# A change to a kernel

A Trainium2 kernel in Tile for eight cores. Each change is traced through the code before it is run; then its result is given, and at the end why.

## The inputs

From the reference program:

~~~python
kernel_name = 'mk_flamingo_gated_d1_seqx_r4_0e3946'
~~~

The reference program's inputs, by name, type and shape, before any split over the cores:

~~~text
x: bfloat16 [4, 512, 512]
ctx_2048: bfloat16 [4, 512, 512]
g_xattn: bfloat16 [1]
g_ffn: bfloat16 [1]
L0_ffn_gate_w: bfloat16 [16, 512]
L0_ffn_gate_b: bfloat16 [16]
L0_ffn_w1: bfloat16 [16, 352, 512]
L0_ffn_b1: bfloat16 [16, 352]
L0_ffn_w2: bfloat16 [16, 512, 352]
L0_ffn_b2: bfloat16 [16, 512]
L0_ffn_w3: bfloat16 [16, 352, 512]
L0_ffn_b3: bfloat16 [16, 352]
L0_ffn_ws1: bfloat16 [704, 512]
L0_ffn_bs1: bfloat16 [704]
L0_ffn_ws2: bfloat16 [512, 704]
L0_ffn_bs2: bfloat16 [512]
L0_ffn_ws3: bfloat16 [704, 512]
L0_ffn_bs3: bfloat16 [704]
~~~

## The kernel

This version passes the check below.

~~~python
import math
import concourse.bass as bass
from concourse import mybir
from concourse.masks import make_identity
A = mybir.AluOpType
F = mybir.ActivationFunctionType
X = mybir.AxisListType.X
BF = mybir.dt.bfloat16
F32 = mybir.dt.float32
U32 = mybir.dt.uint32
GROUPS = [list(range(8))]
CORES = ("core_a", "core_b", "hbm")
VELT = float(2**20 + 1)
SUBN = float(1.5 * 2**14)
def input_shard_spec():
    return {
        "x": (("core_a", "core_b"), "hbm", None),
        "ctx_2048": (("core_a", "core_b"), None, None),
        "L0_ffn_w1": (CORES, None, None),
        "L0_ffn_w2": (CORES, None, None),
        "L0_ffn_w3": (CORES, None, None),
        "L0_ffn_b1": (CORES, None),
        "L0_ffn_b3": (CORES, None),
    }
def body(nc, tc, ins, env):
    P, W, H, U, PS, bank = (env[n] for n in ("P", "W", "H", "U", "PS", "bank"))
    xs, cs, gt, gw, gb, b2e, br, wr, raw2 = (env[n] for n in ("xs", "cs", "gt", "gw", "gb", "b2e", "br", "wr", "raw2"))
    ident, ones16, iota16, cst, rstd, out, NT = (env[n] for n in ("ident", "ones16", "iota16", "cst", "rstd", "out", "NT"))
    def ks(k):
        return slice(128 * k, 128 * k + 128)
    x1 = P.tile([128, 2, 512], F32, name="x1")
    xT = P.tile([128, 2, 2, 4, 64], BF, name="xT")
    XT = [[P.tile([128, 8, 4, 64], BF, name="XT%d%d" % (t, i)) for i in range(2)] for t in range(2)]
    CB = [P.tile([128, 8, 2, 128], BF, name="CB%d" % t) for t in range(2)]
    gT = P.tile([128, 4, 16], BF, name="gT")
    biasT = P.tile([128, 16], F32, name="biasT")
    wq = P.tile([128, 4, 512], BF, name="wq")
    WT = P.tile([128, 8, 2, 4, 128], BF, name="WT")
    W2 = P.tile([128, 8, 512], BF, name="W2")
    tg = P.tile([128, 2], F32, name="tg")
    T = {}
    def x_stats(tt, center=True):
        s6 = W.tile([128, 6], F32, tag="s6", name="s6")
        nc.vector.bn_stats(s6[:], xs[:, tt, :])
        mv = P.tile([128, 2], F32, name="mvx%d" % tt)
        nc.vector.bn_aggr(mv[:], s6[:])
        ng = P.tile([128, 1], F32, name="ng%d" % tt)
        nc.vector.tensor_scalar(ng[:], mv[:, 0:1], -1.0, None, A.mult)
        T["rs", tt], T["ng", tt] = rstd(mv, "x%d" % tt), ng
        if center:
            x_center(tt)
    def x_center(tt):
        ng = T["ng", tt]
        xc = T["xc", tt] = P.tile([128, 512], F32, name="xc%d" % tt)
        nc.scalar.activation(xc[:], xs[:, tt, :], F.Identity, bias=ng[:, 0:1])
    def x_amax(tt):
        a4 = T["a4", tt] = P.tile([128, 4], F32, name="a4_%d" % tt)
        nc.vector.tensor_reduce(a4[:], T["xc", tt][:].rearrange("p (k d) -> p k d", d=128), X, A.max,
                                apply_absolute_value=True)
    def x_floor(tt):
        dq = T["dq", tt] = P.tile([128, 4], F32, name="dq%d" % tt)
        nc.vector.tensor_scalar(dq[:], T["a4", tt][:], T["rs", tt][:, 0:1], 1e-4, A.mult, A.max)
    def x_scales(tt):
        rs, dq = T["rs", tt], T["dq", tt]
        nc.vector.tensor_scalar(dq[:], dq[:], 1.0 / 448.0, None, A.mult)
        s4 = T["s4", tt] = P.tile([128, 4], F32, name="s4_%d" % tt)
        nc.vector.reciprocal(s4[:], dq[:])
        nc.vector.tensor_scalar(s4[:], s4[:], rs[:, 0:1], None, A.mult)
    def x_v(tt):
        v = T["vx", tt] = P.tile([128, 512], F32, name="vx%d" % tt)
        for k in range(4):
            nc.scalar.activation(v[:, ks(k)], T["xc", tt][:, ks(k)], F.Copy, scale=T["s4", tt][:, k:k + 1])
    def rnd1(v, key):
        d = T["d", key] = H.tile([128, 512], F32, tag="d", name="d")
        nc.vector.scalar_tensor_tensor(d[:], v[:], VELT, v[:], A.mult, A.subtract)
    def rnd2(v, key):
        q = T["q", key] = P.tile([128, 512], BF, name="q" + key)
        nc.vector.scalar_tensor_tensor(q[:], v[:], VELT, T["d", key][:], A.mult, A.subtract)
    def rnd3(key):
        q = T["q", key]
        nc.vector.tensor_scalar(q[:], q[:], SUBN, SUBN, A.add, A.subtract)
        return q
    def round_fp8(v, key):
        rnd1(v, key)
        rnd2(v, key)
        return rnd3(key)
    def x_deq(tt):
        q = rnd3("x%d" % tt)
        q2 = T["q2", tt] = P.tile([128, 512], BF, name="q2x%d" % tt)
        dq = T["dq", tt]
        if tt == 0:
            for k in range(4):
                nc.scalar.activation(q2[:, ks(k)], q[:, ks(k)], F.Copy, scale=dq[:, k:k + 1])
        else:
            nc.gpsimd.tensor_tensor(q2[:].rearrange("p (k d) -> p k d", d=128),
                                    q[:].rearrange("p (k d) -> p k d", d=128),
                                    dq[:].unsqueeze(2).to_broadcast([128, 4, 128]), A.mult)
    def x_turn_mm(tt):
        pt = T["xt", tt] = bank("b", BF)
        for k in range(4):
            nc.tensor.transpose(pt[:, ks(k)], T["q2", tt][:, ks(k)], ident[:])
    def x_turn_evac(tt):
        xqt = T["xq", tt] = P.tile([128, 512], BF, name="xqt%d" % tt)
        nc.scalar.activation(xqt[:], T["xt", tt][:, 0:512], F.Copy)
    def x_turn(tt):
        x_turn_mm(tt)
        x_turn_evac(tt)
    def up_weights(j, act=True, tag="a"):
        m = 64 if j == 7 else 128
        pt = bank(tag, BF)
        pv = pt[:].rearrange("p (w k h) -> p w k h", w=2, k=4)
        for w, nm in enumerate(("w1", "w3")):
            raw = wr[nm][0]
            for k in range(4):
                nc.tensor.transpose(pv[:, w, k, 0:m], raw[0:m, j, ks(k)], ident[0:m, 0:m])
        T["wt", j] = pv
        if act:
            up_evac(j)
    def up_evac(j, act=True):
        m = 64 if j == 7 else 128
        if act:
            nc.scalar.activation(WT[:, j, :, :, 0:m], T["wt", j][:, :, :, 0:m], F.Copy)
        else:
            nc.vector.tensor_copy(WT[:, j, :, :, 0:m], T["wt", j][:, :, :, 0:m])
    def down_weights(j, tag="b"):
        pt = T["w2", j] = bank(tag, BF)
        for i in range(2):
            c0 = 128 * (j + i)
            m = min(128, 960 - c0)
            for k in range(4):
                nc.tensor.transpose(pt[0:m, 512 * i + 128 * k:512 * i + 128 * k + 128],
                                    raw2[:, k, c0:c0 + m], ident[:])
    def down_evac(j):
        pt = T["w2", j]
        if j == 6:
            nc.vector.tensor_copy(W2[:, 6, :], pt[:, 0:512])
            nc.vector.tensor_copy(W2[0:64, 7, :], pt[0:64, 512:1024])
        else:
            nc.vector.tensor_copy(W2[:, j:j + 2, :].rearrange("p j d -> p (j d)"), pt[:])
    def att_mm(tt, nbs):
        pa = bank("b")
        T["pa", tt, min(nbs) // 2] = pa
        for nb in nbs:
            for k in range(4):
                nc.tensor.matmul(pa[:, ks(nb % 2)], T["xq", tt][:, ks(k)], wq[:, k, ks(nb)],
                                 start=(k == 0), stop=(k == 3), skip_group_check=True)
    def att_x1(tt, i):
        sl = slice(256 * i, 256 * i + 256)
        if i == 0:
            T["s12", tt] = P.tile([128, 2, 6], F32, name="s12_%d" % tt)
        nc.vector.scalar_tensor_tensor(x1[:, tt, sl], T["pa", tt, i][:, 0:256], tg[:, 0:1], xs[:, tt, sl], A.mult, A.add)
        nc.vector.bn_stats(T["s12", tt][:, i, :], x1[:, tt, sl])
    def ln2(tt):
        mv = T["mv2", tt] = P.tile([128, 2], F32, name="mvy%d" % tt)
        nc.vector.bn_aggr(mv[:], T["s12", tt][:].rearrange("p n s -> p (n s)"))
        if tt == 0:
            rs = T["rs2", tt] = P.tile([128, 1], F32, name="rsy0")
            nc.scalar.activation(rs[:], mv[:, 1:2], F.Ln, bias=cst[:, 0:1])
            nc.scalar.activation(rs[:], rs[:], F.Exp, scale=-0.5)
        else:
            T["rs2", tt] = rstd(mv, "y%d" % tt)
    def ln2_x(tt, i):
        if i == 0:
            T["xn", tt] = P.tile([128, 512], BF, name="xn%d" % tt)
        hf = slice(256 * i, 256 * i + 256)
        nc.vector.tensor_scalar(T["xn", tt][:, hf], x1[:, tt, hf], T["mv2", tt][:, 0:1], T["rs2", tt][:, 0:1],
                                A.subtract, A.mult)
    def ln2_turn(tt, i):
        pt = bank("b", BF)
        for k in range(2):
            nc.tensor.transpose(pt[:, ks(k)], T["xn", tt][:, ks(2 * i + k)], ident[:])
        pv = pt[:, 0:256].rearrange("p (k c n) -> p c k n", k=2, c=2)
        for c in range(2):
            o = xT[:, tt, c, 2 * i:2 * i + 2, :]
            if i == 0:
                nc.scalar.activation(o, pv[:, c, :, :], F.Copy)
            else:
                nc.vector.tensor_copy(o, pv[:, c, :, :])
    def gather(tt):
        for c in range(2):
            dst = XT[tt][c]
            with tc.collective(replica_groups=GROUPS, shared_outs=[dst[:]], sems=1, stream="ag%d%d" % (tt, c)) as cc:
                (recv,) = cc.sems
                inc = cc.remote_dma_broadcast_einops(dst[:].rearrange("p r k n -> p r (k n)"),
                                                     xT[:, tt, c, :, :].rearrange("p k n -> p (k n)"),
                                                     remote_sem=recv, repeat="R p f -> S p R f")
                cc.wait_inc(recv, inc, acquire=[dst[:]])
    def logits(tt):
        pl = T["pl", tt] = bank("b")
        for c in range(2):
            for k in range(4):
                nc.tensor.matmul(pl[64 * c:64 * c + 64, 0:16], xT[:, tt, c, k, :], gT[:, k, :],
                                 start=(k == 0), stop=(k == 3))
        nm = P.tile([128, 1], F32, name="nm%d" % tt)
        nc.vector.tensor_reduce(nm[:], pl[:, 0:16], X, A.max, negate=True)
        ex = T["ex", tt] = P.tile([128, 16], F32, name="ex%d" % tt)
        sm = T["sm", tt] = P.tile([128, 1], F32, name="sm%d" % tt)
        if tt == 0:
            nc.scalar.activation(ex[:], pl[:, 0:16], F.Exp, bias=nm[:, 0:1], accum_out=sm[:])
        else:
            lg = P.tile([128, 16], F32, name="lg%d" % tt)
            nc.vector.tensor_scalar(lg[:], pl[:, 0:16], nm[:, 0:1], None, A.add)
            nc.gpsimd.tensor_tensor(ex[:], cst[:, 2:18], lg[:], A.pow)
    def choose_a(tt):
        ex, sm = T["ex", tt], T["sm", tt]
        if tt == 1:
            nc.vector.tensor_reduce(sm[:], ex[:], X, A.add)
        rc = W.tile([128, 1], F32, tag="rc", name="rc")
        nc.vector.reciprocal(rc[:], sm[:])
        bi = W.tile([128, 16], F32, tag="bi", name="bi")
        nc.vector.scalar_tensor_tensor(bi[:], ex[:], rc[:, 0:1], gb[:], A.mult, A.add)
        m8 = W.tile([128, 8], F32, tag="m8", name="m8")
        nc.vector.max(m8[:], bi[:])
        T["m8", tt], T["bi", tt], T["rc", tt] = m8, bi, rc
    def choose_b(tt):
        ex, m8, bi, rc = T["ex", tt], T["m8", tt], T["bi", tt], T["rc", tt]
        i8 = W.tile([128, 8], U32, tag="i8", name="i8")
        nc.vector.max_index(i8[:], m8[:], bi[:])
        f8 = W.tile([128, 8], F32, tag="f8", name="f8")
        nc.vector.tensor_copy(f8[:], i8[:])
        oh = W.tile([128, 16, 6], F32, tag="oh", name="oh")
        nc.vector.tensor_tensor(oh[:], iota16[:].unsqueeze(2).to_broadcast([128, 16, 6]),
                                f8[:, 0:6].unsqueeze(1).to_broadcast([128, 16, 6]), A.is_equal)
        mk = W.tile([128, 16], F32, tag="mk", name="mk")
        nc.vector.tensor_reduce(mk[:], oh[:], X, A.add)
        cb = T["cb", tt] = P.tile([128, 17], BF, name="cb%d" % tt)
        nc.vector.memset(cb[:, 16:17], 1.0)
        nc.vector.scalar_tensor_tensor(cb[:, 0:16], ex[:], rc[:, 0:1], mk[:], A.mult, A.mult)
    def spread(tt):
        cb = T["cb", tt]
        cbr = P.tile([128, 16, 128], BF, name="cbr%d" % tt)
        for g in range(4):
            pc = bank("b")
            for e in range(4):
                nc.tensor.matmul(pc[:, ks(e)], cb[:, 4 * g + e:4 * g + e + 1].to_broadcast([128, 128]), ident[:],
                                 start=True, stop=True, skip_group_check=True)
            o = cbr[:, 4 * g:4 * g + 4, :].rearrange("p e n -> p (e n)")
            if g % 2 == 0:
                nc.scalar.activation(o, pc[:], F.Copy)
            else:
                nc.vector.tensor_copy(o, pc[:])
        with tc.collective(replica_groups=GROUPS, shared_outs=[CB[tt][:]], sems=1, stream="aa%d" % tt) as cc:
            (recv,) = cc.sems
            inc = cc.remote_dma_broadcast_einops(
                CB[tt][:].rearrange("p r e n -> p r (e n)"),
                cbr[:].rearrange("p (s e) n -> p s (e n)", e=2),
                remote_sem=recv, rearrange="R p S f -> S p R f")
            cc.wait_inc(recv, inc, acquire=[CB[tt][:]])
    def cb_turn(tt):
        pct = bank("b", BF)
        nc.tensor.transpose(pct[0:17, 0:128], T["cb", tt][:], ident[:])
        ct = T["ct", tt] = P.tile([17, 128], BF, name="ct%d" % tt)
        nc.vector.tensor_copy(ct[:], pct[0:17, 0:128])
    x_stats(0)
    am = P.tile([128, 16], BF, name="am")
    def c_amax(i):
        nc.vector.tensor_reduce(am[:, 8 * i:8 * i + 8],
                                cs[:, 2 * i:2 * i + 2, :].rearrange("p n (k d) -> p (n k) d", d=128),
                                X, A.max, apply_absolute_value=True)
    c_amax(0)
    x_amax(0)
    x_floor(0)
    c_amax(1)
    pcs = []
    for nb in range(3):
        pt = bank("b", BF)
        for k in range(4):
            nc.tensor.transpose(pt[:, ks(k)], cs[:, nb, ks(k)], ident[:])
        pcs.append(pt)
    up_weights(0)
    up_weights(1)
    pam = bank("a", BF)
    nc.tensor.transpose(pam[0:16, 0:128], am[:], ident[:])
    x_scales(0)
    mx16 = P.tile([16, 1], F32, name="mx16")
    nc.vector.tensor_reduce(mx16[:], pam[0:16, 0:128], X, A.max)
    dg = P.tile([16, 16], BF, name="dg")
    nc.vector.tensor_scalar(dg[:], ident[0:16, 0:16], mx16[:, 0:1], None, A.mult)
    pbm = bank("a")
    nc.tensor.matmul(pbm[:, 0:16], ones16[:], dg[:], start=True, stop=True)
    nc.scalar.activation(tg[:], gt[:], F.Exp, scale=2.0)
    x_v(0)
    dqw = P.tile([128, 16], F32, name="dqw")
    nc.vector.tensor_scalar(dqw[:], pbm[:, 0:16], 1e-6, 1.0 / 448.0, A.max, A.mult)
    sqw = P.tile([128, 16], F32, name="sqw")
    nc.vector.reciprocal(sqw[:], dqw[:])
    sqk = P.tile([128, 4], F32, name="sqk")
    nc.vector.tensor_scalar(sqk[:], sqw[:, 12:16], VELT, None, A.mult)
    c3 = cs[:, 3, :].rearrange("p (k d) -> p k d", d=128)
    pv = P.tile([128, 4, 128], F32, name="pv")
    pk = P.tile([128, 4, 128], F32, name="pk")
    pq = P.tile([128, 4, 128], BF, name="pq")
    nc.gpsimd.tensor_tensor(pv[:], c3, sqw[:, 12:16].unsqueeze(2).to_broadcast([128, 4, 128]), A.mult)
    nc.gpsimd.tensor_tensor(pk[:], c3, sqk[:].unsqueeze(2).to_broadcast([128, 4, 128]), A.mult)
    nc.gpsimd.tensor_tensor(pv[:], pk[:], pv[:], A.subtract)
    nc.gpsimd.tensor_tensor(pq[:], pk[:], pv[:], A.subtract)
    vc = {}
    def c_v(nb):
        vc[nb] = P.tile([128, 512], F32, name="vc%d" % nb)
        for k in range(4):
            nc.scalar.activation(vc[nb][:, ks(k)], pcs[nb][:, ks(k)], F.Copy,
                                 scale=sqw[:, 4 * nb + k:4 * nb + k + 1])
    def c_deq(nb, src, act):
        for k in range(4):
            sc = dqw[:, 4 * nb + k:4 * nb + k + 1]
            if act:
                nc.scalar.activation(wq[:, k, ks(nb)], src[:, ks(k)], F.Copy, scale=sc)
            else:
                nc.vector.tensor_scalar(wq[:, k, ks(nb)], src[:, ks(k)], sc, None, A.mult)
    c_v(0)
    c_v(1)
    c_v(2)
    rnd1(T["vx", 0], "x0")
    nc.vector.tensor_scalar(tg[:], tg[:], 1.0, None, A.add)
    nc.vector.reciprocal(tg[:], tg[:])
    nc.vector.tensor_scalar(tg[:], tg[:], -2.0, 1.0, A.mult, A.add)
    rnd2(T["vx", 0], "x0")
    x_deq(0)
    up_weights(2, None)
    x_turn_mm(0)
    up_weights(3, None)
    rnd1(vc[0], "c0")
    rnd1(vc[1], "c1")
    rnd2(vc[0], "c0")
    rnd2(vc[1], "c1")
    rnd3("c0")
    c_deq(0, T["q", "c0"], True)
    nc.vector.tensor_scalar(pq[:], pq[:], SUBN, SUBN, A.add, A.subtract)
    pt3 = bank("b", BF)
    for k in range(4):
        nc.tensor.transpose(pt3[:, ks(k)], pq[:, k, :], ident[:])
    rnd1(vc[2], "c2")
    rnd3("c1")
    nc.gpsimd.tensor_tensor(wq[:, :, ks(1)], T["q", "c1"][:].rearrange("p (k d) -> p k d", d=128),
                            dqw[:, 4:8].unsqueeze(2).to_broadcast([128, 4, 128]), A.mult)
    x_turn_evac(0)
    c_deq(3, pt3, True)
    rnd2(vc[2], "c2")
    rnd3("c2")
    c_deq(2, T["q", "c2"], False)
    pg = bank("b", BF)
    for k in range(4):
        nc.tensor.transpose(pg[:, 16 * k:16 * k + 16], gw[:, ks(k)], ident[0:16, 0:16])
    up_evac(2)
    att_mm(0, (0, 1))
    att_x1(0, 0)
    att_mm(0, (3, 2))
    att_x1(0, 1)
    up_evac(3)
    up_weights(4, None)
    up_weights(5, None)
    ln2(0)
    up_evac(4)
    nc.vector.tensor_copy(gT[:].rearrange("p k e -> p (k e)"), pg[:, 0:64])
    x_stats(1, False)
    down_weights(0, "a")
    down_weights(2, "a")
    down_weights(4, "b")
    ln2_x(0, 0)
    ln2_x(0, 1)
    ln2_turn(0, 0)
    ln2_turn(0, 1)
    gather(0)
    up_evac(5)
    logits(0)
    nc.scalar.preload_act_table_set("silu_and_others")
    pbt = bank("a", BF)
    nc.tensor.transpose(pbt[:, 0:16], br[:], ident[0:16, 0:16])
    down_evac(0)
    choose_a(0)
    down_evac(2)
    choose_b(0)
    nc.vector.tensor_copy(biasT[:], pbt[:, 0:16])
    up_weights(6, None, "b")
    down_weights(6, "b")
    down_evac(4)
    x_center(1)
    hl = P.tile([128, 2, 256], BF, name="hl")
    def loc(p, m):
        return p[0:m, 0:256].rearrange("p (t c n) -> p t c n", t=2, c=2)
    def local_up(j):
        m = 64 if j == 7 else 128
        p1, p3 = bank("a"), bank("a")
        for k in range(4):
            nc.tensor.matmul(loc(p1, m), WT[:, j, 0, k, 0:m], xT[:, :, :, k, :], start=(k == 0), stop=(k == 3))
        for k in range(4):
            nc.tensor.matmul(loc(p3, m), WT[:, j, 1, k, 0:m], xT[:, :, :, k, :], start=(k == 0), stop=(k == 3))
        s = H.tile([128, 512], BF, tag="s", name="s")
        nc.scalar.activation(s[0:m, 0:256], p1[0:m, 0:256], F.Silu, bias=biasT[0:m, j:j + 1])
        nc.vector.scalar_tensor_tensor(hl[0:m, j - 6, :], p3[0:m, 0:256], biasT[0:m, 8 + j:9 + j],
                                       s[0:m, 0:256], A.add, A.mult)
    def local_down(tt):
        pz = bank("b")
        sl = ks(tt)
        nc.tensor.matmul(pz[:], T["ct", tt][:], b2e[:], start=True, stop=False)
        nc.tensor.matmul(pz[:], hl[:, 0, sl], W2[:, 6, :], start=False, stop=False)
        nc.tensor.matmul(pz[:], hl[0:64, 1, sl], W2[0:64, 7, :], start=False, stop=True)
        nc.vector.scalar_tensor_tensor(x1[:, tt, :], pz[:], tg[:, 1:2], x1[:, tt, :], A.mult, A.add)
    og = P.tile([128, 2, 8, 512], BF, name="og")
    fo = P.tile([128, 2, 512], BF, name="fo")
    blocks = [(0, 0, 64), (0, 64, 64), (1, 0, 64), (1, 64, 48), (1, 112, 16)]
    last = len(blocks) - 1
    def r3(ap, nt):
        return ap.rearrange("p (r t) -> p r t", t=nt)
    def up(blk, j):
        tt, off, nt = blocks[blk]
        n = 8 * nt
        p1, p3 = bank("a"), bank("a")
        for k in range(4):
            nc.tensor.matmul(r3(p1[:, 0:n], nt), WT[:, j, 0, k, :], XT[tt][off // 64][:, :, k, off % 64:off % 64 + nt],
                             start=(k == 0), stop=(k == 3))
        for k in range(4):
            nc.tensor.matmul(r3(p3[:, 0:n], nt), WT[:, j, 1, k, :], XT[tt][off // 64][:, :, k, off % 64:off % 64 + nt],
                             start=(k == 0), stop=(k == 3))
        s = H.tile([128, 512], BF, tag="s", name="s")
        nc.scalar.activation(s[:, 0:n], p1[:, 0:n], F.Silu, bias=biasT[:, j:j + 1])
        u = U.tile([128, 512], BF, tag="u", name="u")
        nc.vector.scalar_tensor_tensor(u[:, 0:n], p3[:, 0:n], biasT[:, 8 + j:9 + j], s[:, 0:n], A.add, A.mult)
        return u
    def weigh(blk, j, u):
        tt, off, nt = blocks[blk]
        n = 8 * nt
        h = W.tile([128, 512], BF, tag="h%d" % j, name="h%d" % j)
        if j in (0, 1):
            parts = ((0, 128, 0),)
        elif j == 2:
            parts = ((0, 96, 0), (96, 128, 1))
        elif j in (3, 4):
            parts = ((0, 128, 1),)
        else:
            parts = ((0, 64, 1), (64, 128, None))
        for a, b, e in parts:
            if e is None:
                nc.vector.tensor_copy(h[a:b, 0:n], u[a:b, 0:n])
            else:
                nc.vector.tensor_tensor(r3(h[a:b, 0:n], nt), r3(u[a:b, 0:n], nt),
                                        CB[tt][a:b, :, e, off:off + nt], A.mult)
        return h
    def down(blk, hs):
        tt, off, nt = blocks[blk]
        n = 8 * nt
        ya = [bank("b") for _ in range(4)]
        for j in range(NT):
            for k in range(4):
                nc.tensor.matmul(ya[k][:, 0:n], W2[:, j, ks(k)], hs[j][:, 0:n],
                                 start=(j == 0), stop=(j == NT - 1))
        yb = (W.tile([128, 8, 4, nt], BF, tag="yb", name="yb") if nt == 64
              else P.tile([128, 8, 4, nt], BF, name="yb%d" % blk))
        for k in range(4):
            if k % 2 == 0:
                nc.scalar.activation(yb[:, :, k, :], r3(ya[k][:, 0:n], nt), F.Copy)
            else:
                nc.vector.tensor_copy(yb[:, :, k, :], r3(ya[k][:, 0:n], nt))
        rs = T["rs", "y", blk] = P.tile([128, 4, nt], BF, name="rs%d" % blk)
        with tc.collective(replica_groups=GROUPS, shared_outs=[rs[:]], shared_ins=[yb[:]], sems=1,
                           stream="rs%d" % (blk % 2)) as cc:
            (recv,) = cc.sems
            inc = cc.remote_dma_broadcast_einops(
                rs[:].rearrange("p k t -> p (k t)"), yb[:].rearrange("p s k t -> p s (k t)"),
                remote_sem=recv, reduce="R p S f -> S p f", op=A.add)
            cc.wait_inc(recv, inc, acquire=[rs[:]], acquire_for_writing=[yb[:]])
    x1b = P.tile([16, 512], F32, name="x1b")
    def finish(blk):
        tt, off, nt = blocks[blk]
        rs = T["rs", "y", blk]
        pt = bank("a", BF)
        p0 = 0 if blk == last else off
        rows = slice(p0, p0 + nt)
        if blk == last:
            f = P.tile([16, 512], BF, name="fl")
            o = P.tile([16, 8, 512], BF, name="ol")
            fv, ov, xv = f[:], o[:], x1b[:]
        else:
            fv, ov, xv = fo[rows, tt, :], og[rows, tt, :, :], x1[rows, tt, :]
        for k in range(4):
            nc.tensor.transpose(pt[rows, ks(k)], rs[:, k, :], ident[:])
        nc.vector.scalar_tensor_tensor(fv, pt[rows, 0:512], tg[rows, 1:2], xv, A.mult, A.add)
        with tc.collective(replica_groups=GROUPS, shared_outs=[ov], sems=1, stream="og%d" % (blk % 2)) as cc:
            (recv,) = cc.sems
            inc = cc.remote_dma_broadcast_einops(ov, fv, remote_sem=recv, repeat="R p f -> S p R f")
            cc.wait_inc(recv, inc, acquire=[ov])
        nc.sync.dma_start(out=out[128 * tt + off:128 * tt + off + nt, :, :], in_=ov)
    def attention1():
        for i in range(2):
            pa = T["pa", 1, i] = bank("b")
            for k in range(4):
                nc.tensor.matmul(pa[:, 0:256], T["xq", 1][:, ks(k)], wq[:, k, 256 * i:256 * i + 256],
                                 start=(k == 0), stop=(k == 3))
        att_x1(1, 0)
        att_x1(1, 1)
    def normed1():
        ln2_x(1, 0)
        ln2_x(1, 1)
    def turned1():
        ln2_turn(1, 0)
        ln2_turn(1, 1)
        gather(1)
    def rounded1():
        rnd1(T["vx", 1], "x1")
        rnd2(T["vx", 1], "x1")
    def finish_weights():
        up_evac(6, False)
        up_weights(7, None, "b")
    fill = {
        (0, 0): lambda: (finish_weights(), down_evac(6)), (0, 1): lambda: (spread(0), x_amax(1), x_floor(1), cb_turn(0)),
        (0, 2): lambda: (x_scales(1), up_evac(7, False)), (0, 3): lambda: x_v(1),
        (0, 4): rounded1, (0, 5): lambda: x_deq(1),
        (1, 0): lambda: x_turn(1), (1, 1): attention1, (1, 2): lambda: ln2(1), (1, 3): normed1, (1, 4): turned1,
        (1, 5): lambda: logits(1),
        (2, 0): lambda: choose_a(1), (2, 1): lambda: choose_b(1), (2, 2): lambda: spread(1),
        (2, 3): lambda: cb_turn(1), (2, 4): lambda: local_up(6), (2, 5): lambda: local_up(7),
        (3, 0): lambda: (local_down(0), local_down(1), nc.sync.dma_start(out=x1b[:], in_=x1[112:128, 1, :])),
        (3, 1): lambda: finish(0), (3, 2): lambda: finish(1), (3, 5): lambda: finish(2),
    }
    for blk in range(len(blocks)):
        us, hs = [], []
        lag = {0: 4, 2: 5}.get(blk, 1)
        for j in range(NT):
            us.append(up(blk, j))
            if j >= lag:
                hs.append(weigh(blk, j - lag, us[j - lag]))
            if (blk, j) in fill:
                fill[blk, j]()
        for j in range(NT - lag, NT):
            hs.append(weigh(blk, j, us[j]))
        down(blk, hs)
    finish(3)
    finish(4)
def kernel(tc, ins, outs):
    nc = tc.nc
    x, ctx = ins["x"], ins["ctx_2048"]
    out = outs[0][:, :, :].flatten().rearrange("(r s d) -> s r d", r=8, d=512)
    NT = 6
    with tc.sbuf_pool(name="big", bufs=1) as P, tc.sbuf_pool(name="work", bufs=2) as W, \
            tc.sbuf_pool(name="hbuf", bufs=3) as H, tc.sbuf_pool(name="ubuf", bufs=8) as U, tc.psum_pool(name="ps", bufs=4) as PS:
        def bank(tag, dt=F32):
            return PS.tile([128, 512 if dt == F32 else 1024], dt, tag=tag, name=tag)
        nc.scalar.preload_act_table_set("natural_log_exp_and_others")
        xs = P.tile([128, 2, 512], BF, name="xs")
        xr = x[:, :, :].flatten().rearrange("(t p d) -> p t d", p=128, d=512)
        cs = P.tile([128, 4, 512], BF, name="cs")
        cr = ctx[:, :, :].flatten().rearrange("(n p d) -> p n d", p=128, d=512)
        nc.sync.dma_start(out=xs[:, 0, :], in_=xr[:, 0, :])
        for i in range(2):
            nc.sync.dma_start(out=cs[:, 2 * i:2 * i + 2, :], in_=cr[:, 2 * i:2 * i + 2, :])
        wr = {}
        for nm, sh in (("w1", "ws1"), ("w3", "ws3")):
            raw = P.tile([128, 8, 512], BF, name="raw" + nm)
            flat = ins["L0_ffn_" + nm][:, :, :].flatten().rearrange("(h d) -> h d", d=512)
            wr[nm] = (raw, flat, ins["L0_ffn_" + sh])
        def load_up(a, b):
            for nm in ("w1", "w3"):
                raw, flat, shd = wr[nm]
                nc.sync.dma_start(out=raw[:, a:b, :],
                                  in_=flat[128 * a:128 * b, :].rearrange("(j p) d -> p j d", p=128))
        load_up(0, 1)
        load_up(1, 2)
        gt = P.tile([128, 2], BF, name="gt")
        nc.sync.dma_start(out=gt[:, 0:1], in_=ins["g_xattn"][:].partition_broadcast(128))
        nc.sync.dma_start(out=gt[:, 1:2], in_=ins["g_ffn"][:].partition_broadcast(128))
        gw = P.tile([16, 512], BF, name="gw")
        nc.sync.dma_start(out=gw[:], in_=ins["L0_ffn_gate_w"][:, :])
        gb = P.tile([128, 16], BF, name="gb")
        nc.sync.dma_start(out=gb[:], in_=ins["L0_ffn_gate_b"][:].partition_broadcast(128))
        nc.sync.dma_start(out=xs[:, 1, :], in_=xr[:, 1, :])
        load_up(2, 5)
        pid = nc.sync.partition_id()
        for nm in ("w1", "w3"):
            raw, flat, shd = wr[nm]
            nc.sync.dma_start(out=raw[0:64, 5, :], in_=flat[640:704, :])
            nc.sync.dma_start(out=raw[64:128, 5, :], in_=shd[bass.ds(pid * 64, 64), :])
        br = P.tile([16, 128], BF, name="br")
        nc.gpsimd.memset(br[:], 0.0)
        for i, (nm, sh) in enumerate((("b1", "bs1"), ("b3", "bs3"))):
            bfl = ins["L0_ffn_" + nm][:, :].flatten()
            bsh = ins["L0_ffn_" + sh]
            nc.sync.dma_start(out=br[8 * i:8 * i + 5, :], in_=bfl[0:640].rearrange("(j p) -> j p", p=128))
            nc.sync.dma_start(out=br[8 * i + 5:8 * i + 6, 0:64], in_=bfl[640:704].unsqueeze(0))
            nc.sync.dma_start(out=br[8 * i + 5:8 * i + 6, 64:128], in_=bsh[bass.ds(pid * 64, 64)].unsqueeze(0))
            nc.sync.dma_start(out=br[8 * i + 6:8 * i + 7, :], in_=bsh[512:640].unsqueeze(0))
            nc.sync.dma_start(out=br[8 * i + 7:8 * i + 8, 0:64], in_=bsh[640:704].unsqueeze(0))
        raw2 = P.tile([128, 4, 960], BF, name="raw2")
        w2, ws2 = ins["L0_ffn_w2"], ins["L0_ffn_ws2"]
        for e in range(2):
            nc.sync.dma_start(out=raw2[:, :, 352 * e:352 * e + 352],
                              in_=w2[e, :, :].rearrange("(k p) h -> p k h", p=128))
        w2v = ws2[:, :].rearrange("(k p) h -> p k h", p=128)
        nc.sync.dma_start(out=raw2[:, :, 704:768], in_=w2v[:, :, bass.ds(pid * 64, 64)])
        for nm in ("w1", "w3"):
            raw, flat, shd = wr[nm]
            nc.sync.dma_start(out=raw[:, 6, :], in_=shd[512:640, :])
            nc.sync.dma_start(out=raw[0:64, 7, :], in_=shd[640:704, :])
        nc.sync.dma_start(out=raw2[:, :, 768:960], in_=w2v[:, :, 512:704])
        b2e = P.tile([17, 512], BF, name="b2e")
        nc.sync.dma_start(out=b2e[0:16, :], in_=ins["L0_ffn_b2"][:, :])
        nc.sync.dma_start(out=b2e[16:17, :], in_=ins["L0_ffn_bs2"][:].unsqueeze(0))
        ident = P.tile([128, 128], BF, name="ident")
        make_identity(nc, ident[:])
        ones16 = P.tile([16, 128], BF, name="ones16")
        nc.vector.memset(ones16[:], 1.0)
        iota16 = P.tile([128, 16], F32, name="iota16")
        nc.gpsimd.iota(iota16[:], pattern=[[1, 16]], base=0, channel_multiplier=0,
                       allow_small_or_imprecise_dtypes=True)
        cst = P.tile([128, 18], F32, name="cst")
        nc.gpsimd.memset(cst[:, 0:1], 1e-5)
        nc.gpsimd.memset(cst[:, 1:2], -0.5)
        nc.gpsimd.memset(cst[:, 2:18], math.e)
        def rstd(mv, key):
            rs = P.tile([128, 1], F32, name="rs" + key)
            nc.vector.tensor_scalar(rs[:], mv[:, 1:2], 1e-5, None, A.add)
            nc.gpsimd.tensor_tensor(rs[:], rs[:], cst[:, 1:2], A.pow)
            return rs
        xq = {}
        order = tc.manual_schedule(engines={mybir.EngineType.PE, mybir.EngineType.Activation, mybir.EngineType.DVE})
        with order:
            body(nc, tc, ins, locals())
~~~

## The check

Each version is built for the chip and then run in the instruction-level simulator with its race detector on. The run must end, and the outputs must be finite and agree with the reference within bounds. A version can fail by a data race, a semaphore race, a deadlock, NaN or inf, wrong values, a read of memory that it has not written, or a refusal by the build. The simulator fills memory that was never written with NaN and refuses most reads of bytes that still belong to an earlier tile. Tile gives a tile its slot at its first write; tiles of one tag take their slots in the order in which the code first writes them, while other ready work may be reordered; a deadlock over slots is found when the kernel is built. The race detector takes semaphore waits and drains, with what follows from them, as order. Queue order serves between TensorE's matmuls and transposes, except in the row-tile case below; on another engine it does not order a compute instruction's write after an earlier compute instruction's read, whatever the distance. It also counts as data races, when nothing orders them, two engines on one PSUM bank and 32-partition quadrant, reads included; two matmuls from different row tiles of one tiling mode into one bank and quadrant; and two Pool instructions in which different Q7 cores both read or both write the same 16 partitions, the cores being counted from each operand's start partition. A wait on an engine's compute instruction covers its earlier compute instructions. Most reads of SBUF or PSUM bytes last written under another tensor's name are refused, padding included.

## Change 1, to the kernel above

~~~diff
--- before.py
+++ after.py
@@ -24,24 +24,27 @@
     }
 def body(nc, tc, ins, env):
     P, W, H, U, PS, bank = (env[n] for n in ("P", "W", "H", "U", "PS", "bank"))
-    xs, cs, gt, gw, gb, b2e, br, wr, raw2 = (env[n] for n in ("xs", "cs", "gt", "gw", "gb", "b2e", "br", "wr", "raw2"))
+    xs, cs, gt, gw, gb, br, wr, raw2 = (env[n] for n in ("xs", "cs", "gt", "gw", "gb", "br", "wr", "raw2"))
+    W2, D, pid = (env[n] for n in ("W2", "D", "pid"))
     ident, ones16, iota16, cst, rstd, out, NT = (env[n] for n in ("ident", "ones16", "iota16", "cst", "rstd", "out", "NT"))
     def ks(k):
         return slice(128 * k, 128 * k + 128)
     x1 = P.tile([128, 2, 512], F32, name="x1")
     xT = P.tile([128, 2, 2, 4, 64], BF, name="xT")
     XT = [[P.tile([128, 8, 4, 64], BF, name="XT%d%d" % (t, i)) for i in range(2)] for t in range(2)]
-    CB = [P.tile([128, 8, 2, 128], BF, name="CB%d" % t) for t in range(2)]
+    CB = [P.tile([128, 2, 8, 128], BF, name="CB%d" % t) for t in range(2)]
+    hl = P.tile([128, 2, 256], BF, name="hl")
     gT = P.tile([128, 4, 16], BF, name="gT")
     biasT = P.tile([128, 16], F32, name="biasT")
     wq = P.tile([128, 4, 512], BF, name="wq")
     WT = P.tile([128, 8, 2, 4, 128], BF, name="WT")
-    W2 = P.tile([128, 8, 512], BF, name="W2")
     tg = P.tile([128, 2], F32, name="tg")
     T = {}
+    def x_bn(tt):
+        s6 = T["s6", tt] = P.tile([128, 6], F32, name="s6_%d" % tt)
+        nc.vector.bn_stats(s6[:], xs[:, tt, :])
     def x_stats(tt, center=True):
-        s6 = W.tile([128, 6], F32, tag="s6", name="s6")
-        nc.vector.bn_stats(s6[:], xs[:, tt, :])
+        s6 = T["s6", tt]
         mv = P.tile([128, 2], F32, name="mvx%d" % tt)
         nc.vector.bn_aggr(mv[:], s6[:])
         ng = P.tile([128, 1], F32, name="ng%d" % tt)
@@ -227,30 +230,21 @@
         nc.vector.memset(cb[:, 16:17], 1.0)
         nc.vector.scalar_tensor_tensor(cb[:, 0:16], ex[:], rc[:, 0:1], mk[:], A.mult, A.mult)
     def spread(tt):
-        cb = T["cb", tt]
-        cbr = P.tile([128, 16, 128], BF, name="cbr%d" % tt)
-        for g in range(4):
-            pc = bank("b")
-            for e in range(4):
-                nc.tensor.matmul(pc[:, ks(e)], cb[:, 4 * g + e:4 * g + e + 1].to_broadcast([128, 128]), ident[:],
-                                 start=True, stop=True, skip_group_check=True)
-            o = cbr[:, 4 * g:4 * g + 4, :].rearrange("p e n -> p (e n)")
-            if g % 2 == 0:
-                nc.scalar.activation(o, pc[:], F.Copy)
-            else:
-                nc.vector.tensor_copy(o, pc[:])
-        with tc.collective(replica_groups=GROUPS, shared_outs=[CB[tt][:]], sems=1, stream="aa%d" % tt) as cc:
+        pct = bank("b", BF)
+        nc.tensor.transpose(pct[64:81, 0:128], T["cb", tt][:], ident[:])
+        ct = hl[64:81, 1, ks(tt)]
+        nc.vector.tensor_copy(ct, pct[64:81, 0:128])
+        call = P.tile([128, 8, 128], BF, name="call%d" % tt)
+        with tc.collective(replica_groups=GROUPS, shared_outs=[call[64:80, :, :]], sems=1, stream="aa%d" % tt) as cc:
             (recv,) = cc.sems
-            inc = cc.remote_dma_broadcast_einops(
-                CB[tt][:].rearrange("p r e n -> p r (e n)"),
-                cbr[:].rearrange("p (s e) n -> p s (e n)", e=2),
-                remote_sem=recv, rearrange="R p S f -> S p R f")
-            cc.wait_inc(recv, inc, acquire=[CB[tt][:]])
-    def cb_turn(tt):
-        pct = bank("b", BF)
-        nc.tensor.transpose(pct[0:17, 0:128], T["cb", tt][:], ident[:])
-        ct = T["ct", tt] = P.tile([17, 128], BF, name="ct%d" % tt)
-        nc.vector.tensor_copy(ct[:], pct[0:17, 0:128])
+            inc = cc.remote_dma_broadcast_einops(call[64:80, :, :], hl[64:80, 1, ks(tt)],
+                                                 remote_sem=recv, repeat="R p f -> S p R f")
+            cc.wait_inc(recv, inc, acquire=[call[64:80, :, :]])
+        cd = D.tile([16, 1024], BF, name="cd%d" % tt)
+        nc.sync.dma_start(out=cd[:, :], in_=call[64:80, :, :].rearrange("p r n -> p (r n)"))
+        nc.sync.dma_start(out=CB[tt][:].rearrange("p e r n -> p (e r n)"),
+                          in_=cd[:, :].flatten()[bass.ds(pid * 2048, 2048)].partition_broadcast(128))
+    x_bn(0)
     x_stats(0)
     am = P.tile([128, 16], BF, name="am")
     def c_amax(i):
@@ -352,7 +346,7 @@
     ln2(0)
     up_evac(4)
     nc.vector.tensor_copy(gT[:].rearrange("p k e -> p (k e)"), pg[:, 0:64])
-    x_stats(1, False)
+    x_bn(1)
     down_weights(0, "a")
     down_weights(2, "a")
     down_weights(4, "b")
@@ -366,16 +360,17 @@
     nc.scalar.preload_act_table_set("silu_and_others")
     pbt = bank("a", BF)
     nc.tensor.transpose(pbt[:, 0:16], br[:], ident[0:16, 0:16])
+    x_stats(1, False)
+    choose_a(0)
     down_evac(0)
-    choose_a(0)
-    down_evac(2)
     choose_b(0)
     nc.vector.tensor_copy(biasT[:], pbt[:, 0:16])
+    down_evac(2)
     up_weights(6, None, "b")
     down_weights(6, "b")
-    down_evac(4)
+    spread(0)
+    up_weights(7, None, "b")
     x_center(1)
-    hl = P.tile([128, 2, 256], BF, name="hl")
     def loc(p, m):
         return p[0:m, 0:256].rearrange("p (t c n) -> p t c n", t=2, c=2)
     def local_up(j):
@@ -392,9 +387,8 @@
     def local_down(tt):
         pz = bank("b")
         sl = ks(tt)
-        nc.tensor.matmul(pz[:], T["ct", tt][:], b2e[:], start=True, stop=False)
-        nc.tensor.matmul(pz[:], hl[:, 0, sl], W2[:, 6, :], start=False, stop=False)
-        nc.tensor.matmul(pz[:], hl[0:64, 1, sl], W2[0:64, 7, :], start=False, stop=True)
+        nc.tensor.matmul(pz[:], hl[:, 0, sl], W2[:, 6, :], start=True, stop=False)
+        nc.tensor.matmul(pz[:], hl[0:81, 1, sl], W2[0:81, 7, :], start=False, stop=True)
         nc.vector.scalar_tensor_tensor(x1[:, tt, :], pz[:], tg[:, 1:2], x1[:, tt, :], A.mult, A.add)
     og = P.tile([128, 2, 8, 512], BF, name="og")
     fo = P.tile([128, 2, 512], BF, name="fo")
@@ -434,7 +428,7 @@
                 nc.vector.tensor_copy(h[a:b, 0:n], u[a:b, 0:n])
             else:
                 nc.vector.tensor_tensor(r3(h[a:b, 0:n], nt), r3(u[a:b, 0:n], nt),
-                                        CB[tt][a:b, :, e, off:off + nt], A.mult)
+                                        CB[tt][a:b, e, :, off:off + nt], A.mult)
         return h
     def down(blk, hs):
         tt, off, nt = blocks[blk]
@@ -498,23 +492,18 @@
     def rounded1():
         rnd1(T["vx", 1], "x1")
         rnd2(T["vx", 1], "x1")
-    def finish_weights():
-        up_evac(6, False)
-        up_weights(7, None, "b")
     fill = {
-        (0, 0): lambda: (finish_weights(), down_evac(6)), (0, 1): lambda: (spread(0), x_amax(1), x_floor(1), cb_turn(0)),
-        (0, 2): lambda: (x_scales(1), up_evac(7, False)), (0, 3): lambda: x_v(1),
-        (0, 4): rounded1, (0, 5): lambda: x_deq(1),
-        (1, 0): lambda: x_turn(1), (1, 1): attention1, (1, 2): lambda: ln2(1), (1, 3): normed1, (1, 4): turned1,
-        (1, 5): lambda: logits(1),
-        (2, 0): lambda: choose_a(1), (2, 1): lambda: choose_b(1), (2, 2): lambda: spread(1),
-        (2, 3): lambda: cb_turn(1), (2, 4): lambda: local_up(6), (2, 5): lambda: local_up(7),
+        (0, 0): lambda: (down_evac(4), x_amax(1), x_floor(1)), (0, 1): lambda: (up_evac(6, False), x_scales(1)),
+        (0, 2): lambda: (x_v(1), down_evac(6), up_evac(7, False)),
+        (0, 3): rounded1, (0, 4): lambda: x_deq(1), (0, 5): lambda: x_turn(1),
+        (1, 0): attention1, (1, 1): lambda: ln2(1), (1, 2): normed1, (1, 3): turned1, (1, 4): lambda: logits(1),
+        (2, 0): lambda: spread(1), (2, 2): lambda: local_up(6), (2, 3): lambda: local_up(7),
         (3, 0): lambda: (local_down(0), local_down(1), nc.sync.dma_start(out=x1b[:], in_=x1[112:128, 1, :])),
         (3, 1): lambda: finish(0), (3, 2): lambda: finish(1), (3, 5): lambda: finish(2),
     }
     for blk in range(len(blocks)):
         us, hs = [], []
-        lag = {0: 4, 2: 5}.get(blk, 1)
+        lag = {0: 5, 2: 5}.get(blk, 1)
         for j in range(NT):
             us.append(up(blk, j))
             if j >= lag:
@@ -523,6 +512,9 @@
                 fill[blk, j]()
         for j in range(NT - lag, NT):
             hs.append(weigh(blk, j, us[j]))
+        if blk == 1:
+            choose_a(1)
+            choose_b(1)
         down(blk, hs)
     finish(3)
     finish(4)
@@ -532,7 +524,8 @@
     out = outs[0][:, :, :].flatten().rearrange("(r s d) -> s r d", r=8, d=512)
     NT = 6
     with tc.sbuf_pool(name="big", bufs=1) as P, tc.sbuf_pool(name="work", bufs=2) as W, \
-            tc.sbuf_pool(name="hbuf", bufs=3) as H, tc.sbuf_pool(name="ubuf", bufs=8) as U, tc.psum_pool(name="ps", bufs=4) as PS:
+            tc.sbuf_pool(name="hbuf", bufs=3) as H, tc.sbuf_pool(name="ubuf", bufs=8) as U, tc.psum_pool(name="ps", bufs=4) as PS, \
+            tc.tile_pool(name="dram", bufs=1, space=bass.MemoryType.DRAM) as D:
         def bank(tag, dt=F32):
             return PS.tile([128, 512 if dt == F32 else 1024], dt, tag=tag, name=tag)
         nc.scalar.preload_act_table_set("natural_log_exp_and_others")
@@ -591,9 +584,9 @@
             nc.sync.dma_start(out=raw[:, 6, :], in_=shd[512:640, :])
             nc.sync.dma_start(out=raw[0:64, 7, :], in_=shd[640:704, :])
         nc.sync.dma_start(out=raw2[:, :, 768:960], in_=w2v[:, :, 512:704])
-        b2e = P.tile([17, 512], BF, name="b2e")
-        nc.sync.dma_start(out=b2e[0:16, :], in_=ins["L0_ffn_b2"][:, :])
-        nc.sync.dma_start(out=b2e[16:17, :], in_=ins["L0_ffn_bs2"][:].unsqueeze(0))
+        W2 = P.tile([128, 8, 512], BF, name="W2")
+        nc.sync.dma_start(out=W2[64:80, 7, :], in_=ins["L0_ffn_b2"][:, :])
+        nc.sync.dma_start(out=W2[80:81, 7, :], in_=ins["L0_ffn_bs2"][:].unsqueeze(0))
         ident = P.tile([128, 128], BF, name="ident")
         make_identity(nc, ident[:])
         ones16 = P.tile([16, 128], BF, name="ones16")
~~~

### Trace

1. Diff inventory, in order.
 - Env: `b2e` leaves; `W2`, `D`, `pid` enter.
 - `CB` becomes `[128, 2, 8, 128]`. `hl` is declared early. `W2` moves to `kernel`.
 - `x_bn` is split out of `x_stats`, and `s6` moves from pool W to pool P.
 - `spread` is rewritten: one "b" bank, `hl[64:81, 1, ...]`, `call`, a DRAM tile `cd`, and two `nc.sync` DMAs. `cb_turn`, `cbr` and `ct` go.
 - Setup order: `x_stats(1, False)`, `choose_a(0)`, the `down_evac` calls, `spread(0)` and `up_weights(7)` move.
 - `local_down` has two matmuls, the second with K = 81.
 - `weigh` swaps the CB indices.
 - `fill` is shifted; the lag of block 0 goes from 4 to 5; `choose_a/b(1)` run before `down(1)`.
 - A DRAM pool is added; W2 rows 64 to 80 of block 7 come by DMA.

2. Names. `body(nc, tc, ins, locals())` runs inside the `with`, after `W2`, `D` and `pid` are bound. `x_bn(0)` precedes `x_stats(0)`. `x_bn(1)` precedes `x_stats(1, False)`, so `T["s6", 1]` exists. `T["ct"]` has no reader left, nor does `b2e`.

3. Does the new path deliver the same weights? The old one sent expert 2s+e of rank r's tokens to core s, as `CB[p, r, e, n]`.
 - The new one transposes cb `[128, 17]` into 17 partitions: rows 64 to 79 hold the 16 experts and row 80 the ones from `memset(cb[:, 16:17], 1.0)`.
 - `repeat="R p f -> S p R f"` fills `call[64+e, r, n]` on every core.
 - `cd` row e, column 128r+n is that value. Flattened from `pid * 2048`, the 2048 elements are rows 2·pid and 2·pid+1.
 - For pid 0 that is rows 0 and 1. For pid 3 it starts at 6144, rows 6 and 7. For pid 7 it is 14336 to 16384, the exact end of 16 × 1024.
 - They land as `(e r n)`, which is CB's layout. `CB[tt][a:b, e, :, off:off + nt]` is `[rows, 8, nt]`, as before.

 The values agree, provided that `pid` numbers cores as the collective's ranks do; the shared-weight slices do not prove it. GROUPS is `list(range(8))`, so rank and core number coincide.

4. Is the transpose legal? `pct[64:81, 0:128]` has M = 17 at column tile 64, K = 128, and bf16 output. The Trainium skill's tensor page allows output start partitions 0/32/64/96, and 64 to 80 stay inside one quadrant. Each output row has 128 elements at unit step from an aligned start, so every pair fills an aligned word, as the PSUM page requires. The vector copy reads PSUM at 64 and writes SBUF at 64 as bf16, and SBUF has no narrow-write rule.

5. Are the bytes of `hl` disjoint and complete? `spread(0)` writes `hl[64:81, 1, 0:128]` and `spread(1)` columns 128 to 255. `local_up(6)` writes `hl[0:128, 0, :]`; `local_up(7)` has m = 64 and writes `hl[0:64, 1, :]`. So `hl[0:81, 1, sl]` is wholly written before `local_down` at (3, 0): `spread` at setup and (2, 0), `local_up` at (2, 2) and (2, 3). Partitions 81 and up of index 1 are never read. The broadcast reads 64:80 and no later write touches those bytes.

6. W2 row block 7: the DMAs write 64:80 and 80:81. `down_evac(6)` writes `W2[0:64, 7, :]` and `W2[:, 6, :]`. The other evacuations cover j = 0 to 5. Row 80 of `hl` is ones against bs2, and rows 64 to 79 are gate weights against b2. The contraction over 81 equals the old sum of two matmuls. The first matmul of `pz` now carries `start=True` with K = 128 and full width. The second has K = 81, which needs more than 64 rows and so the full array height, and thus no second row tile.

7. PSUM slots of tag "b" around setup. Live at `up_weights(6, None, "b")`: down_weights(4) only, since the ln2 turns and `pl` are evacuated by earlier ACT and DVE work.
 - Then uw6 and dw6, then `pct`, makes four.
 - `up_weights(7)` needs a fifth. `pct` is freed by the copy in `spread(0)`. That copy's DVE predecessors are `choose_b(0)`, the biasT copy and `down_evac(2)`, none of which waits on later PE work.
 - Then dw4, uw6, dw6 and uw7 fill all four slots until `down_evac(4)` at (0, 0).

 Does anything between need "b"? `up(0, j)` uses "a" only. The next "b" is `x_turn(1)` at (0, 5), after evacuations at (0, 0), (0, 1) and (0, 2).

8. Would a fixed rotation of slots deadlock here? Then uw6 would wait for dw4's slot, freed by `down_evac(4)`, which now follows the DVE part of `up(0, 0)`, which needs PE work after uw6. That would be a cycle. The allocator, however, takes slots from a free pool, and three are free by then, so uw6 has no such wait. This closes under that rule.

9. Tag "a": after pbt, `up(0,0)` takes two slots. Of uw4, uw5, dw0, dw2 and pbt, uw4 and uw5 are evacuated by ACT before, and dw0, pbt and dw2 by DVE copies that stand before the loop. No cycle.

10. Later "b" use. `down(0)` needs four: xt1 is evacuated by ACT at (0, 5), ahead of the `yb` copies. At (1, 0) `attention1` takes two, freed by those copies. The two ln2 turns come at (1, 3) and `pl` at (1, 4); `pl` is read by `nm` and `lg` on DVE before `down(1)`. `spread(1)` at (2, 0) takes one, copied at once. No holder waits on a later PE instruction.

11. The work-ahead. In block 0 with lag 5, u0 to u5 are live before the first `weigh`: six of `bufs=8`. DVE stops at (0, 5) on CB[0], whose producers (transpose, copy, broadcast, two SP DMAs) were all issued before the loop. Peers reach the same send without needing block 0, so no cross-core cycle arises. For block 2, `spread(1)` at (2, 0) precedes the first `weigh` at j = 5.

12. Chain of the second half: x_center(1) on ACT needs `ng` from `x_stats(1, False)`, which is earlier. x_amax (0, 0), x_scales (0, 1), x_v (0, 2), rounded1 (0, 3), x_deq (0, 4), x_turn (0, 5) each read what the previous produced. `choose_a(1)` comes after `logits(1)` at (1, 4).

13. The DRAM round trip: are the two SP DMAs ordered? The DMA page says that one queue does not order a read after a write. `cd` is a Tile tile, so its write and the `bass.ds` read are a tracked dependence, and Tile emits the semaphore wait. The read of `call` follows `wait_inc(..., acquire=[call[64:80, :, :]])`. Only partitions 64 to 79 of `call` are read.

14. Operand forms: `flatten` on a contiguous DRAM tile, `bass.ds` with the SP-held `pid`, then `partition_broadcast(128)` each occur in some form for input loads; here they are combined. A repeated source is allowed for a DMA. Space: `cbr` (2 × 4096 B) and b2e go and `call` (2 × 2048 B) comes, so SBUF shrinks.

15. Weighing: no fault is found. The riskiest access is the `pid`-offset read of `cd`, closed by Tile's tracking of the `cd` tile and by the end bound 16384. The remaining doubts are the slot choice for uw6 and the builder's treatment of the dynamic DRAM read. The forecast is a pass.

Verdict before the run: it passes the check (chance of passing: 77 in 100).

### Result

The version passed the check.

## Why change 1 passed

A near version deadlocked:

~~~text
concourse.bass_interp.DeadlockException: Deadlock detected!
Tile b_542 (needed by I-543, InstMatmult from kernel.py::234) is waiting for a slot of tag 'b' (without tag= or offset=, a tile's tag is its name) of pool 'ps' (bufs=4); all of that tag's slots are held by b_438, b_515, b_524, b_533.
If the tiles on a line above must be live at the same time, raise bufs= for their tag or give some of them another tag.
Core 0, ins I-544, InstTensorCopy from kernel.py::236 deadlocked waiting for instruction I-543, InstMatmult from kernel.py::234 to complete in instruction I-544
[cut]
~~~

From that version to this one:

~~~diff
--- before.py
+++ after.py
@@ -369,6 +369,6 @@
     up_weights(6, None, "b")
     down_weights(6, "b")
+    spread(0)
     up_weights(7, None, "b")
-    spread(0)
     x_center(1)
     def loc(p, m):
~~~

The tightest place is tag "b" of pool `ps`, four slots, during setup. In the passing order, `down_weights(4, "b")`, `up_weights(6, None, "b")` and `down_weights(6, "b")` hold three; `pct` of `spread(0)` takes the fourth. `nc.vector.tensor_copy(ct, pct[64:81, 0:128])` frees it without needing any later "b" tile, so `up_weights(7, None, "b")` can take a slot. The four are then held until `down_evac(4)` at (0, 0), `up_evac(6, False)` at (0, 1), and `down_evac(6)` and `up_evac(7, False)` at (0, 2).

The line that keeps this right is `spread(0)` standing before `up_weights(7, None, "b")`. In the near version the two are swapped. Its message shows tag "b" full, held by b_438, b_515, b_524 and b_533, while b_542 waits. By the diff's line numbers `kernel.py::234` is the transpose in `spread`, so b_542 is `pct`; by the code the four holders are dw4, uw6, dw6 and uw7. I-544, the `InstTensorCopy` from `kernel.py::236`, is the `pct` copy, and it waits for I-543, that transpose. DVE is in manual order, so that copy stands ahead of every evacuation that would free a slot: a cycle.

The deciding rule comes from the code and the message: a tile waiting for a slot must not need a release that its own engines, in manual order, issue after an instruction that waits on that tile.

On a chip. No chip run of this version is shown, and a pass in the simulator leaves that open.

The trace in hindsight. Step 7 decided it: it counted the four slots, and saw that `pct` is freed before `up_weights(7)` needs its slot. Step 8 rests on a guess about the allocator, "three are free by then", though the pass and the four named holders fit it.



The result settles in the simulator the rank numbering of step 3 and the `bass.ds` read of `cd` in step 14, and at the build the slot choice for uw6.

To carry over. When a tile of a full PSUM tag is inserted or moved under a manual engine order, list the current holders and check that each release the new tile needs is issued before any instruction that waits on that tile.
